# A change to a kernel

A Trainium2 kernel in raw Bass. Each change is traced through the code before it is run; then its result is given, and at the end why.

## The inputs

From the reference program:

~~~python
kernel_name = 'mk_adj_resnorm_d1_adj_r2_ec7791'
_drawn_inputs = setup_inputs
def setup_inputs(seed: int=0):
    np.random.seed(seed)
    _w = jnp.asarray
    def _rec_inputs():
        import jax
        import jax.numpy as jnp
        _gk = jax.random.key(seed)
        x = -9.806e-05 + 1 * jax.random.normal(jax.random.fold_in(_gk, 1), (4096, 64), jnp.float32)
        _a = jax.random.bernoulli(jax.random.fold_in(_gk, 2), 0.000488281, (4096, 4096))
        adj = _a.astype(jnp.int32)
        return (x, adj)
    x, adj = _rec_inputs()
    def _L0_gnn_setup():
        import jax, jax.numpy as jnp
        import numpy as np
        ALPHA = 0.2
        NEG_BIG = -9000000000000000.0
        key = jax.random.key(seed)
        k1, k2, k3, k4, k5 = jax.random.split(key, 5)
        N, M, F_in, F_out = (4096, 4096, 64, 64)
        item_embs = jax.random.normal(k1, (N, F_in), dtype=jnp.float32)
        entity_embs = jax.random.normal(k2, (M, F_in), dtype=jnp.float32)
        adj = jax.random.randint(k3, (N, M), 0, 2, dtype=jnp.int32)
        W = jax.random.normal(k4, (F_in, F_out), dtype=jnp.float32)
        a = jax.random.normal(k5, (2 * F_out, 1), dtype=jnp.float32)
        return {'item_embs': item_embs, 'entity_embs': entity_embs, 'adj': adj, 'W': W, 'a': a}
    _L0_gnn_all = _L0_gnn_setup()
    _L0_gnn_in = {k: v for k, v in _L0_gnn_all.items() if k in ('entity_embs', 'W', 'a')}
    del _L0_gnn_all
    return {'x': x, 'adj': adj, 'L0_gnn_entity_embs': _L0_gnn_in['entity_embs'], 'L0_gnn_W': _L0_gnn_in['W'], 'L0_gnn_a': _L0_gnn_in['a']}
def setup_inputs(seed=0):
    import zlib
    import numpy as np
    out = dict(_drawn_inputs(seed))
    spreads = {}
    factors = {}
    for name, (base, spread) in spreads.items():
        noise = np.random.default_rng([zlib.crc32(name.encode()), seed]).standard_normal(out[name].shape)
        drawn = base * np.exp(spread * noise) if base else spread * noise
        out[name] = jnp.asarray(drawn.astype(out[name].dtype))
    for name, factor in factors.items():
        out[name] = (out[name] * factor).astype(out[name].dtype)
    return out
~~~

## The kernel

This version passes the check below. Lines that stand in the diff are not repeated here, as marked.

~~~python
from contextlib import ExitStack
import concourse.bass as bass
from concourse import mybir
ALU = mybir.AluOpType
ACT = mybir.ActivationFunctionType
BF16 = mybir.dt.bfloat16
F32 = mybir.dt.float32
I32 = mybir.dt.int32
U16 = mybir.dt.uint16
AX_X = mybir.AxisListType.X
RMAX = bass.bass_isa.ReduceOp.max
P = 128
ALPHA = 0.2
EPS = 1e-5
WALL = 2.0 ** 90
LEVELS = 65000.0
WIDTHS = (512, 1024, 1024, 1024, 512)
def gat_layernorm(nc: bass.Bass, adj_t, x_rows, ent_rows, w_t, a_cols, out):
    F = w_t.shape[0]
    NJ, NI = P * ent_rows.shape[1], P * x_rows.shape[1]
    WIDTH = WIDTHS
    BLOCKS, IB = len(WIDTH), max(WIDTH)
    START = [sum(WIDTH[:b]) for b in range(BLOCKS)]
    TILES = NJ // P
    PAIRS = TILES // 2
    CH = IB // P
    C_ALL = NI // P
    FE = F + 2
    BANK = 512
    BC = 4
    LAG = 4
    RING = PAIRS + LAG + 3
    AHEAD = 2
    PEEL = LAG + 8
    PR = 4
    with ExitStack() as ctx:
        def sb(name, shape, dt):
# ... lines 38 to 54 stand in the diff
        ent3 = ent[:, :].rearrange("p (t f) -> p t f", f=FE)
        xr = sb("xr", [P, C_ALL, F], F32)
# ... lines 57 to 70 stand in the diff
        q = sb("q", [P, CH], F32)
# ... lines 72 to 78 stand in the diff
        uniform = sb("uniform", [P, CH, FE], F32)
        rden = sb("rden", [P, CH], F32)
        h = sb("h", [P, CH, F], F32)
        neg = sb("neg", [P, CH, F], F32)
        eneg = neg
        y = sb("y", [P, CH, F], F32)
        sq = neg
        mean = sb("mean", [P, CH], F32)
        var = sb("var", [P, CH], F32)
        rstd = sb("rstd", [P, CH], F32)
        wall_col = sb("wall_col", [P, 1], F32)
        half = sb("half", [P, CH], F32)
# ... lines 91 to 104 stand in the diff
        ident_zero = sem("ident_zero")
        ident_made = sem("ident_made")
        pad_made = sem("pad_made")
        wall_made = sem("wall_made")
        half_made = sem("half_made")
        wa_mm = sem("wa_mm")
        wa_made = sem("wa_made")
        sum_mm = sem("sum_mm")
        setup = sem("setup")
        ext_made = sem("ext_made")
        gext_made = sem("gext_made")
        sum_made = sem("sum_made")
        walls_made = sem("walls_made")
# ... lines 118 to 124 stand in the diff
        topT_made = sem("topT_made")
        col = sem("col")
        rows_mm = sem("rows_mm")
        rows_made = sem("rows_made")
        numer_copied = sem("numer_copied")
        numerT_made = sem("numerT_made")
        uniform_made = sem("uniform_made")
        fin = sem("fin")
# ... lines 133 to 155 stand in the diff
                    do(k, u)
                if k <= BLOCKS:
                    with eng.Fori(PEEL // 2, PAIRS // 2) as w:
                        do(k, w * 2)
                        do(k, w * 2 + 1, 1)
        def second(k, u, lag=LAG):
            early = isinstance(u, int) and u < lag
            b, v = (k - 2, u + PAIRS - lag) if early else (k - 1, u - lag)
            return (b, v) if 0 <= b < BLOCKS else None
        block = ctx.enter_context(nc.Block())
        @block.sync
        def _(sp):
            sp.dma_start(wt[:, :], w_t).then_inc(w_loaded, 16)
            sp.dma_start(ac[:, :], a_cols).then_inc(w_loaded, 16)
            sp.dma_start(ent_in, ent_rows).then_inc(ent_loaded, 16)
            def load(k, u, odd):
                if not (k == 0 and isinstance(u, int) and u < 2):
                    sp.wait_ge(walls_made, PAIRS * k + u - 1)
                w = WIDTH[k]
                src = adj_t[NJ * START[k]:NJ * (START[k] + w)].rearrange("(v p m) -> v p m", p=P, m=2 * w)
                src = src[bass.ds(u, 1)].rearrange("v p m -> (v p) m")
                sp.dma_start(adj_in[:, odd, 0:2 * w], src).then_inc(adj_loaded[odd], 16)
            load(0, 0, 0)
            load(0, 1, 1)
            load(0, 2, 0)
            load(0, 3, 1)
            sp.dma_start(xr[:, :, :], x_rows).then_inc(x_loaded, 16)
            for k in range(BLOCKS + 2):
                if k < BLOCKS:
                    with sp.Fori(2 if k == 0 else 0, 3 * PAIRS // 8) as w:
                        load(k, w * 2, 0)
                        load(k, w * 2 + 1, 1)
                if k >= 2:
                    b = k - 2
                    sp.wait_ge(fin, FINS * (b + 1))
                    here = slice(START[b] // P, (START[b] + WIDTH[b]) // P)
                    sp.dma_start(out[:, here, :], yout[:, 0:WIDTH[b] // P, :]).then_inc(out_stored, 16)
                if k < BLOCKS:
                    with sp.Fori(3 * PAIRS // 8, PAIRS // 2) as w:
                        load(k, w * 2, 0)
                        load(k, w * 2 + 1, 1)
            sp.wait_ge(out_stored, 16 * BLOCKS)
        @block.scalar
        def _(act):
# ... lines 200 to 228 stand in the diff
                    b, v = second(k, u, LAG + AHEAD)
# ... lines 230 to 242 stand in the diff
        def _(pool):
            nc.gpsimd.memset(ident[:, :], 0.0).then_inc(ident_zero, 1)
# ... lines 245 to 250 stand in the diff
            nc.gpsimd.partition_all_reduce(gext[:, :], ext[:, :], P, RMAX).then_inc(gext_made, 1)
            nc.gpsimd.tensor_copy(ent3[:, :, 0:F], ent_in).then_inc(ent_made, 1)
            pool.wait_ge(x_loaded, 16)
            nc.gpsimd.tensor_tensor(x_wa, xr[:, :, :], wa[:, 0, :].unsqueeze(1).to_broadcast([P, C_ALL, F]),
                                    ALU.mult).then_inc(x_wa_made, 1)
            def step(k, u, odd=None):
                odd = u % 2 if odd is None and isinstance(u, int) else (odd or 0)
                if k >= 2 and isinstance(u, int) and u == LAG:
                    b = k - 2
                    pool.wait_ge(sum_made, 1)
                    pool.wait_ge(col, COLS * (b + 1))
                    ch, c0 = WIDTH[b] // P, START[b] // P
                    nc.gpsimd.tensor_tensor(uniform[:, 0:ch, :],
# ... lines 264 to 288 stand in the diff
            n_setup = [0]
            def link(ins):
                n_setup[0] += 1
                ins.then_inc(setup, 1)
                dve.wait_ge(setup, n_setup[0])
            nc.vector.memset(wall_col[:, :], WALL).then_inc(wall_made, 1)
            nc.vector.memset(ones[:, :], 1.0).then_inc(ones_made, 1)
            dve.wait_ge(wa_mm, 1)
            nc.vector.tensor_copy(wa[:, :, :].rearrange("p s f -> p (s f)"), aux[:, 0:2 * F]).then_inc(wa_made, 1)
            dve.wait_ge(ent_loaded, 16)
            dve.wait_ge(wa_made, 1)
            link(nc.vector.tensor_tensor(ent_wa, ent_in, wa[:, 1, :].unsqueeze(1).to_broadcast([P, TILES, F]),
                                         ALU.mult))
            link(nc.vector.tensor_reduce(s2[:, :], ent_wa, AX_X, ALU.add))
# ... lines 303 to 310 stand in the diff
            link(nc.vector.reciprocal(sc[:, 2:3], sc[:, 1:2]))
            link(nc.vector.tensor_scalar(s2_lev[:, :], s2[:, :], gext[:, 1:2], sc[:, 2:3], ALU.add, ALU.mult))
            link(nc.vector.tensor_scalar(s2_lev[:, :], s2_lev[:, :], 1.0, None, ALU.add))
# ... lines 314 to 320 stand in the diff
                n = [COLS * b]
                def chain(ins):
                    n[0] += 1
                    ins.then_inc(col, 1)
                    dve.wait_ge(col, n[0])
                ch, c0 = WIDTH[b] // P, START[b] // P
                here = slice(c0, c0 + ch)
                dve.wait_ge(topT_made, b + 1)
                if b == 0:
                    dve.wait_ge(s1_made, 1)
                else:
                    dve.wait_ge(rows_mm, b)
                chain(nc.vector.tensor_reduce(q[:, 0:ch], aux[:, 0:WIDTH[b]].rearrange("p (c j) -> p c j", j=P), AX_X, ALU.max))
                chain(nc.vector.tensor_scalar(bare[:, here], q[:, 0:ch], 0.0, None, ALU.is_equal))
                chain(nc.vector.tensor_scalar(mu[:, 0:ch], q[:, 0:ch], sc[:, 1:2], gext[:, 1:2], ALU.mult, ALU.subtract))
# ... lines 336 to 344 stand in the diff
                    n[0] += 1
                    ins.then_inc(fin, 1)
                    if hold:
                        dve.wait_ge(fin, n[0])
                ch, c0 = WIDTH[b] // P, START[b] // P
                wide = [P, ch, F]
                xs = xr[:, c0:c0 + ch, :]
                if part == 0:
                    dve.wait_ge(numerT_made, b + 1)
                    dve.wait_ge(uniform_made, b + 1)
                    banks, per = ch // BC, BC * FE
                    tr = aux[:, 0:banks * BANK].rearrange("p (a r) -> p a r", r=BANK)[:, :, 0:per]
                    uni = uniform[:, 0:ch, :].rearrange("p (a c) f -> p a (c f)", a=banks)
                    chain(nc.vector.tensor_tensor(uni, tr, uni, ALU.add))
                    chain(nc.vector.reciprocal(rden[:, 0:ch].unsqueeze(2), uniform[:, 0:ch, F:F + 1]))
                    chain(nc.vector.tensor_tensor(h[:, 0:ch, :], uniform[:, 0:ch, 0:F], rden[:, 0:ch].unsqueeze(2).to_broadcast(wide),
                                                  ALU.mult))
                    if b == 0:
                        dve.wait_ge(x_loaded, 16)
                    chain(nc.vector.tensor_tensor(h[:, 0:ch, :], h[:, 0:ch, :], xs, ALU.add))
                    if b >= 1:
                        dve.wait_ge(out_stored, 16 * b)
                    chain(nc.vector.tensor_scalar(neg[:, 0:ch, :], h[:, 0:ch, :], 0.0, None, ALU.min), hold=False)
                if part == 1:
                    dve.wait_ge(eneg_made, b + 1)
                    chain(nc.vector.scalar_tensor_tensor(out=h[:, 0:ch, :], in0=h[:, 0:ch, :], scalar=0.0, in1=eneg[:, 0:ch, :],
                                                         op0=ALU.max, op1=ALU.add))
                    chain(nc.vector.scalar_tensor_tensor(out=h[:, 0:ch, :], in0=h[:, 0:ch, :], scalar=-1.0, in1=xs,
                                                         op0=ALU.add, op1=ALU.add))
                    chain(nc.vector.tensor_reduce(mean[:, 0:ch], h[:, 0:ch, :], AX_X, ALU.add))
                    chain(nc.vector.tensor_scalar(mean[:, 0:ch], mean[:, 0:ch], 1.0 / F, None, ALU.mult))
                    chain(nc.vector.tensor_tensor(y[:, 0:ch, :], h[:, 0:ch, :], mean[:, 0:ch].unsqueeze(2).to_broadcast(wide),
                                                  ALU.subtract), hold=False)
                if part == 2:
                    dve.wait_ge(sq_made, b + 1)
                    chain(nc.vector.tensor_reduce(var[:, 0:ch], sq[:, 0:ch, :], AX_X, ALU.add))
                    chain(nc.vector.tensor_scalar(var[:, 0:ch], var[:, 0:ch], 1.0 / F, EPS, ALU.mult, ALU.add), hold=False)
                if part == 3:
                    dve.wait_ge(rstd_made, b + 1)
                    chain(nc.vector.tensor_tensor(yout[:, 0:ch, :], y[:, 0:ch, :],
                                                  rstd[:, 0:ch].unsqueeze(2).to_broadcast(wide), ALU.mult), hold=False)
            def step(k, u, odd=None):
                g = PAIRS * k + u
                fixed = isinstance(u, int)
                odd = u % 2 if odd is None and fixed else (odd or 0)
                if 1 <= k <= BLOCKS and fixed and u == 0:
                    top_ends(k - 1)
                if k < BLOCKS:
                    dve.wait_ge(walls_made, g + 1)
                    first = fixed and u == 0
                    dst = top if first else level
                    if first and k >= 1:
                        dve.wait_ge(topf_made, k)
                    if not first and not (k == 0 and fixed and u == 1):
                        dve.wait_ge(top_made, (PAIRS - 1) * k + u - 1)
                    for t in range(2):
                        nc.vector.tensor_scalar(dst[:, t, 0:WIDTH[k]], slot(k, u, t, 1), 0.0, s2_lev[:, bass.ds(2 * u + t, 1)],
                                                ALU.is_equal, ALU.mult).then_inc(level_made, 1)
                sec = second(k, u)
                for t in range(2):
# ... lines 405 to 427 stand in the diff
                        nc.vector.tensor_tensor(now, now, level[:, :, 0:WIDTH[k]],
# ... lines 429 to 442 stand in the diff
            pe.wait_ge(w_loaded, 32)
            for n in range(2):
                mm = nc.tensor.matmul(aux[:, n * F:(n + 1) * F], ac[:, n:n + 1].to_broadcast([F, P]), wt[:, :],
                                      start=True, stop=True)
            mm.then_inc(wa_mm, 1)
            pe.wait_ge(ent_made, 1)
# ... lines 449 to 485 stand in the diff
                        at = c // BC * BANK + c % BC * FE
# ... lines 487 to 508 stand in the diff
def kernel(x, adj, L0_gnn_entity_embs, L0_gnn_W, L0_gnn_a):
    import numpy as np
    import concourse.bacc as bacc
    from concourse.bass_utils import run_bass_kernel_spmd
    x, adj, ent, w, a = (np.asarray(v) for v in (x, adj, L0_gnn_entity_embs, L0_gnn_W, L0_gnn_a))
    n_i, n_j = adj.shape
    f = w.shape[1]
    pairs = n_j // 256
    cut = [sum(WIDTHS[:b]) for b in range(len(WIDTHS) + 1)]
    assert cut[-1] == n_i
    arrays = {
        "adj_t": np.concatenate([adj[lo:hi].reshape(hi - lo, pairs, 2, 128).transpose(1, 3, 2, 0).reshape(-1)
                                 for lo, hi in zip(cut, cut[1:])]),
        "x_rows": x.reshape(n_i // 128, 128, f).transpose(1, 0, 2),
        "ent_rows": ent.reshape(n_j // 128, 128, f).transpose(1, 0, 2),
        "w_t": w.T,
        "a_cols": a.reshape(2, f).T,
    }
    arrays = {k: np.ascontiguousarray(v) for k, v in arrays.items()}
    nc = bacc.Bacc("TRN2", target_bir_lowering=False, num_devices=1)
    args = {k: nc.dram_tensor(k, v.shape, mybir.dt.from_np(v.dtype), kind="ExternalInput").ap()
            for k, v in arrays.items()}
    out = nc.dram_tensor("out", (128, n_i // 128, f), F32, kind="ExternalOutput").ap()
    gat_layernorm(nc, out=out, **args)
    r = run_bass_kernel_spmd(nc, [arrays], core_ids=[0])
    return r.results[0]["out"].transpose(1, 0, 2).reshape(n_i, f)
~~~

## The check

Each version is built for the chip and then run in the instruction-level simulator with its race detector on. The run must end, and the outputs must be finite and agree with the reference within bounds. A version can fail by a data race, a semaphore race, a deadlock, NaN or inf, wrong values, a read of memory that it has not written, or a refusal by the build. The simulator fills memory that was never written with NaN and refuses most reads of bytes that still belong to an earlier tile. The race detector takes semaphore waits and drains, with what follows from them, as order. Queue order serves between TensorE's matmuls and transposes, except in the row-tile case below; on another engine it does not order a compute instruction's write after an earlier compute instruction's read, whatever the distance. It also counts as data races, when nothing orders them, two engines on one PSUM bank and 32-partition quadrant, reads included; two matmuls from different row tiles of one tiling mode into one bank and quadrant; and two Pool instructions in which different Q7 cores both read or both write the same 16 partitions, the cores being counted from each operand's start partition. A wait on an engine's compute instruction covers its earlier compute instructions. Most reads of SBUF or PSUM bytes last written under another tensor's name are refused, padding included.

## Change 1, to the kernel above

~~~diff
--- before.py
+++ after.py
@@ -38,17 +38,17 @@
             return ctx.enter_context(nc.sbuf_tensor(name, shape, dt))
         def sem(name):
             return ctx.enter_context(nc.semaphore(name))
-        aux = ctx.enter_context(nc.psum_tensor("aux", [P, 4 * BANK], F32))
-        numer = [ctx.enter_context(nc.psum_tensor(f"numer{i}", [P, IB], F32)) for i in range(2)]
+        aux = ctx.enter_context(nc.psum_tensor("aux", [P, IB], F32))
+        shift = ctx.enter_context(nc.psum_tensor("shift", [P, 2, IB], F32))
+        numer = ctx.enter_context(nc.psum_tensor("numer", [P, IB], F32))
         adj_in = sb("adj_in", [P, 2, 2 * IB], I32)
         walls = sb("walls", [P, RING * 2 * IB], BF16)
         level = sb("level", [P, 2, IB], U16)
         top = sb("top", [P, 2, IB], U16)
         topf = sb("topf", [P, IB], F32)
-        row_a = sb("row_a", [P, 2, IB], F32)
-        row_b = sb("row_b", [P, 2, IB], F32)
+        s1_row = sb("s1_row", [P, NI], F32)
+        shift_rows = sb("shift_rows", [2, 2, IB], BF16)
         z = sb("z", [P, 4, IB], F32)
-        masked = sb("masked", [P, 2, IB], F32)
         prob = sb("prob", [P, PR, IB], F32)
         ZR = 4
         ent = sb("ent", [P, TILES * FE], F32)
@@ -57,14 +57,17 @@
         numer_sb = sb("numer_sb", [P, IB], F32)
         ident = sb("ident", [P, P], F32)
         ones = sb("ones", [P, P], F32)
+        ident_bf = sb("ident_bf", [P, P], BF16)
+        minus_ident = sb("minus_ident", [P, P], BF16)
+        ones_bf = sb("ones_bf", [2, P], BF16)
         wt = sb("wt", [F, F], F32)
         ac = sb("ac", [F, 2], F32)
         wa = sb("wa", [P, 2, F], F32)
         s2 = sb("s2", [P, TILES], F32)
-        s2_08 = sb("s2_08", [P, TILES], F32)
-        s2_02 = sb("s2_02", [P, TILES], F32)
+        s2_minus = sb("s2_minus", [P, TILES], F32)
         s2_lev = sb("s2_lev", [P, TILES], F32)
         s1 = sb("s1", [P, C_ALL], F32)
+        s1_08 = sb("s1_08", [P, C_ALL], F32)
         ext = sb("ext", [P, 2], F32)
         gext = sb("gext", [P, 2], F32)
         sc = sb("sc", [P, 4], F32)
@@ -72,7 +75,7 @@
         mu = sb("mu", [P, CH], F32)
         sm = sb("sm", [P, CH], F32)
         mx = sb("mx", [P, CH], F32)
-        col_a = sb("col_a", [P, CH], F32)
+        parts = sb("parts", [P, CH, 2], BF16)
         col_b = sb("col_b", [P, CH], F32)
         bare = sb("bare", [P, C_ALL], F32)
         ent_sum = sb("ent_sum", [P, FE], F32)
@@ -91,14 +94,16 @@
         yout = neg
         ent_in = prob[:, 0:2, :].rearrange("p t i -> p (t i)")[:, 0:TILES * F].rearrange("p (t f) -> p t f", f=F)
         ent_wa = z[:, 0:2, :].rearrange("p t i -> p (t i)")[:, 0:TILES * F].rearrange("p (t f) -> p t f", f=F)
-        x_wa = masked[:, :, :].rearrange("p t i -> p (t i)")[:, 0:C_ALL * F].rearrange("p (t f) -> p t f", f=F)
+        x_wa = prob[:, 2:4, :].rearrange("p t i -> p (t i)")[:, 0:C_ALL * F].rearrange("p (t f) -> p t f", f=F)
         adj_loaded = [sem(f"adj_loaded{i}") for i in range(2)]
         w_loaded = sem("w_loaded")
         ent_loaded = sem("ent_loaded")
         ent_made = sem("ent_made")
         x_wa_made = sem("x_wa_made")
         s1_made = sem("s1_made")
-        dve_masked = sem("dve_masked")
+        s1_mm = sem("s1_mm")
+        s1_row_made = sem("s1_row_made")
+        bf_made = sem("bf_made")
         x_loaded = sem("x_loaded")
         out_stored = sem("out_stored")
         ones_made = sem("ones_made")
@@ -118,7 +123,7 @@
         level_made = sem("level_made")
         top_made = sem("top_made")
         z_made = sem("z_made")
-        masked_made = sem("masked_made")
+        shift_made = sem("shift_made")
         prob_made = sem("prob_made")
         prob_used = sem("prob_used")
         topf_made = sem("topf_made")
@@ -133,23 +138,14 @@
         eneg_made = sem("eneg_made")
         sq_made = sem("sq_made")
         rstd_made = sem("rstd_made")
-        COLS = 7
+        COLS = 8
+        TOTAL = TILES * BLOCKS
+        NUMER_LAG = 3
         FINS = 13
         NEG_AT, Y_AT, VAR_AT = 5, 10, 12
         def slot(b, v, t=0, n=2):
             s = ((PAIRS * b + v) % RING) * (2 * IB)
             return walls[:, bass.ds(s + t * WIDTH[b], n * WIDTH[b])]
-        def masked_ready(eng, b, v, t, odd):
-            if b < BLOCKS - 1:
-                eng.wait_ge(masked_made, TILES * b + 2 * v + t + 1)
-                return
-            twos = (v - odd) // 2
-            if odd and t:
-                eng.wait_ge(dve_masked, twos + 1)
-            else:
-                eng.wait_ge(masked_made, TILES * b + twos * 3 + 2 * odd + t + 1)
-        def dves_own(b, t, odd):
-            return b == BLOCKS - 1 and odd == 1 and t == 1
         def steps(eng, do):
             for k in range(BLOCKS + 2):
                 for u in range(PEEL):
@@ -200,29 +196,32 @@
             def step(k, u, odd=None):
                 odd = u % 2 if odd is None and isinstance(u, int) else (odd or 0)
                 g = PAIRS * k + u
+                if 1 <= k <= BLOCKS and isinstance(u, int) and u == 0:
+                    w, i0 = WIDTH[k - 1], START[k - 1]
+                    act.wait_ge(s1_mm, k)
+                    nc.scalar.copy(s1_row[:, i0:i0 + w], aux[:, 0:w]).then_inc(s1_row_made, 1)
                 if 1 <= k <= BLOCKS and isinstance(u, int) and u == AHEAD + 3:
                     w = WIDTH[k - 1]
                     act.wait_ge(rows_mm, k)
-                    nc.scalar.copy(row_a[:, (k - 1) % 2, 0:w], aux[:, 0:w]).then_inc(rows_made, 1)
-                    nc.scalar.copy(row_b[:, (k - 1) % 2, 0:w], aux[:, IB:IB + w]).then_inc(rows_made, 1)
+                    nc.scalar.copy(shift_rows[:, (k - 1) % 2, 0:w], aux[0:2, 0:w]).then_inc(rows_made, 1)
                 if k >= 2 and isinstance(u, int):
                     b = k - 2
                     w, ch = WIDTH[b], WIDTH[b] // P
-                    if u == LAG + AHEAD + 2:
+                    if u == LAG + AHEAD + 1:
                         act.wait_ge(prob_used, TILES * (b + 1))
                         if b >= 1:
                             act.wait_ge(numerT_made, b)
-                        nc.scalar.copy(numer_sb[0:FE, 0:w], numer[b % 2][0:FE, 0:w]).then_inc(numer_copied, 1)
-                    if u == LAG + AHEAD + 3:
+                        nc.scalar.copy(numer_sb[0:FE, 0:w], numer[0:FE, 0:w]).then_inc(numer_copied, 1)
+                    if u == LAG + AHEAD + 4:
                         act.wait_ge(fin, FINS * b + NEG_AT)
                         nc.scalar.activation(eneg[:, 0:ch, :], neg[:, 0:ch, :], ACT.Exp).then_inc(eneg_made, 1)
-                    if u == LAG + AHEAD + 4:
+                    if u == LAG + AHEAD + 5:
                         act.wait_ge(fin, FINS * b + Y_AT)
                         nc.scalar.activation(sq[:, 0:ch, :], y[:, 0:ch, :], ACT.Square).then_inc(sq_made, 1)
                 if k < BLOCKS:
                     act.wait_ge(adj_loaded[odd], 16 * (PAIRS // 2 * k + 1) + 8 * (u - odd))
                     if k >= 2 or (k == 1 and not (isinstance(u, int) and u < RING - PAIRS)):
-                        act.wait_ge(masked_made, 2 * (g - RING + 1))
+                        act.wait_ge(shift_made, 2 * (g - RING + 1))
                     nc.scalar.activation(slot(k, u), adj_in[:, odd, 0:2 * WIDTH[k]], ACT.Relu,
                                          bias=wall_col[:, :], scale=-WALL).then_inc(walls_made, 1)
                 if second(k, u, LAG + AHEAD):
@@ -230,13 +229,15 @@
                     place = 2 * ((odd + LAG + AHEAD) % 2)
                     for t in range(2):
                         n = TILES * b + 2 * v + t
-                        masked_ready(act, b, v, t, (odd + LAG + AHEAD) % 2)
+                        act.wait_ge(z_made, n + 1)
                         if b == 0 and isinstance(v, int) and v == 0:
                             act.wait_ge(ent_made, 1)
+                        if b == 0 and isinstance(v, int) and v == 1:
+                            act.wait_ge(s1_made, 1)
                         if not (b == 0 and isinstance(v, int) and v < PR // 2):
                             act.wait_ge(prob_used, n + 1 - PR)
-                        nc.scalar.activation(prob[:, place + t, 0:WIDTH[b]], masked[:, t, 0:WIDTH[b]], ACT.Exp,
-                                             bias=s2_02[:, bass.ds(2 * v + t, 1)]).then_inc(prob_made, 1)
+                        nc.scalar.activation(prob[:, place + t, 0:WIDTH[b]], z[:, place + t, 0:WIDTH[b]], ACT.Exp,
+                                             bias=s2[:, bass.ds(2 * v + t, 1)]).then_inc(prob_made, 1)
             act.wait_ge(wall_made, 1)
             steps(act, step)
         @block.gpsimd
@@ -245,6 +246,10 @@
             pool.wait_ge(ident_zero, 1)
             nc.gpsimd.affine_select(out=ident[:, :], in_=ident[:, :], compare_op=ALU.not_equal, fill=1.0, base=0,
                                     pattern=[[-1, P]], channel_multiplier=1).then_inc(ident_made, 1)
+            pool.wait_ge(ident_made, 1)
+            nc.gpsimd.tensor_copy(ident_bf[:, :], ident[:, :]).then_inc(bf_made, 1)
+            nc.gpsimd.memset(ones_bf[:, :], 1.0).then_inc(bf_made, 1)
+            nc.gpsimd.tensor_scalar(minus_ident[:, :], ident[:, :], -1.0, None, ALU.mult).then_inc(bf_made, 1)
             nc.gpsimd.memset(ent3[:, :, F:FE], 1.0).then_inc(pad_made, 1)
             nc.gpsimd.memset(half[:, :], -0.5).then_inc(half_made, 1)
             pool.wait_ge(ext_made, 2)
@@ -264,25 +269,11 @@
                                             bare[:, c0:c0 + ch].unsqueeze(2).to_broadcast([P, ch, FE]),
                                             ent_sum[:, :].unsqueeze(1).to_broadcast([P, ch, FE]),
                                             ALU.mult).then_inc(uniform_made, 1)
-                if k >= 2 and isinstance(u, int) and u == LAG + 5:
+                if k >= 2 and isinstance(u, int) and u == LAG + 6:
                     b = k - 2
                     pool.wait_ge(fin, FINS * b + VAR_AT)
                     ch = WIDTH[b] // P
                     nc.gpsimd.tensor_tensor(rstd[:, 0:ch], var[:, 0:ch], half[:, 0:ch], ALU.pow).then_inc(rstd_made, 1)
-                if second(k, u):
-                    b, v = second(k, u)
-                    for t in range(2):
-                        n = TILES * b + 2 * v + t
-                        if dves_own(b, t, (odd + LAG) % 2):
-                            continue
-                        pool.wait_ge(z_made, n + 1)
-                        if b == 0 and isinstance(v, int) and v == 0:
-                            pool.wait_ge(s1_made, 1)
-                        if not (b == 0 and isinstance(v, int) and v == 0):
-                            pool.wait_ge(prob_made, n - 1)
-                        nc.gpsimd.tensor_tensor(masked[:, t, 0:WIDTH[b]], z[:, 2 * ((odd + LAG) % 2) + t, 0:WIDTH[b]],
-                                                slot(b, v, t, 1),
-                                                ALU.subtract).then_inc(masked_made, 1)
             steps(pool, step)
         @block.vector
         def _(dve):
@@ -303,8 +294,7 @@
             nc.vector.tensor_reduce(ext[:, 0:1], s2[:, :], AX_X, ALU.max).then_inc(ext_made, 1)
             link(nc.vector.tensor_scalar(s2_lev[:, :], s2[:, :], -1.0, None, ALU.mult))
             nc.vector.tensor_reduce(ext[:, 1:2], s2_lev[:, :], AX_X, ALU.max).then_inc(ext_made, 1)
-            nc.vector.tensor_scalar(s2_08[:, :], s2[:, :], 1.0 - ALPHA, None, ALU.mult)
-            link(nc.vector.tensor_scalar(s2_02[:, :], s2[:, :], ALPHA, None, ALU.mult))
+            link(nc.vector.tensor_scalar(s2_minus[:, :], s2[:, :], -(1.0 - ALPHA), None, ALU.mult))
             dve.wait_ge(gext_made, 1)
             link(nc.vector.tensor_tensor(sc[:, 0:1], gext[:, 0:1], gext[:, 1:2], ALU.add))
             link(nc.vector.tensor_scalar(sc[:, 1:2], sc[:, 0:1], 1e-6, 1.0 / LEVELS, ALU.max, ALU.mult))
@@ -314,7 +304,7 @@
             def top_ends(b):
                 dve.wait_ge(top_made, (PAIRS - 1) * (b + 1))
                 if b >= 1:
-                    dve.wait_ge(rows_mm, b)
+                    dve.wait_ge(topT_made, b)
                 w = WIDTH[b]
                 nc.vector.tensor_tensor(topf[:, 0:w], top[:, 0, 0:w], top[:, 1, 0:w], ALU.max).then_inc(topf_made, 1)
             def columns(b):
@@ -336,9 +326,10 @@
                 chain(nc.vector.tensor_tensor(sm[:, 0:ch], mu[:, 0:ch], s1[:, here], ALU.add))
                 chain(nc.vector.scalar_tensor_tensor(out=mx[:, 0:ch], in0=sm[:, 0:ch], scalar=ALPHA, in1=sm[:, 0:ch],
                                                      op0=ALU.mult, op1=ALU.max))
-                chain(nc.vector.tensor_tensor(col_a[:, 0:ch], s1[:, here], mx[:, 0:ch], ALU.subtract))
                 chain(nc.vector.scalar_tensor_tensor(out=col_b[:, 0:ch], in0=s1[:, here], scalar=ALPHA, in1=mx[:, 0:ch],
                                                      op0=ALU.mult, op1=ALU.subtract))
+                chain(nc.vector.tensor_copy(parts[:, 0:ch, 0], col_b[:, 0:ch]))
+                chain(nc.vector.tensor_tensor(parts[:, 0:ch, 1], col_b[:, 0:ch], parts[:, 0:ch, 0], ALU.subtract))
             def finish(b, part):
                 n = [FINS * b + {0: 0, 1: NEG_AT, 2: Y_AT, 3: VAR_AT}[part]]
                 def chain(ins, hold=True):
@@ -405,23 +396,15 @@
                     if sec:
                         b, v = sec
                         n = TILES * b + 2 * v + t
-                        if fixed and v == 0 and t == 0:
-                            dve.wait_ge(rows_made, 2 * (b + 1))
-                        mine = (odd + LAG) % 2
-                        if b == BLOCKS - 1 and not (fixed and v < ZR // 2):
-                            masked_ready(dve, b, v - ZR // 2, t, mine)
-                        elif not (b == 0 and fixed and v < ZR // 2):
-                            dve.wait_ge(masked_made, n + 1 - ZR)
+                        dve.wait_ge(shift_made, n + 1)
+                        if not (b == 0 and fixed and v < 2):
+                            dve.wait_ge(prob_made, n + 1 - ZR)
+                        cols = slice(START[b], START[b] + WIDTH[b])
                         nc.vector.scalar_tensor_tensor(out=z[:, 2 * ((odd + LAG) % 2) + t, 0:WIDTH[b]],
-                                                       in0=row_a[:, b % 2, 0:WIDTH[b]],
-                                                       scalar=s2_08[:, bass.ds(2 * v + t, 1)], in1=row_b[:, b % 2, 0:WIDTH[b]],
-                                                       op0=ALU.add, op1=ALU.max).then_inc(z_made, 1)
-                        if dves_own(b, t, mine):
-                            w = WIDTH[b]
-                            dve.wait_ge(z_made, n + 1)
-                            dve.wait_ge(prob_made, n - 1)
-                            nc.vector.tensor_tensor(masked[:, t, 0:w], z[:, 2 * mine + t, 0:w], slot(b, v, t, 1),
-                                                    ALU.subtract).then_inc(dve_masked, 1)
+                                                       in0=s1_row[:, cols],
+                                                       scalar=s2_minus[:, bass.ds(2 * v + t, 1)],
+                                                       in1=shift[:, t, 0:WIDTH[b]],
+                                                       op0=ALU.max, op1=ALU.add).then_inc(z_made, 1)
                     if t == 0 and k < BLOCKS and not first:
                         dve.wait_ge(level_made, 2 * (g + 1))
                         now = top[:, :, 0:WIDTH[k]]
@@ -429,14 +412,15 @@
                                                 ALU.max).then_inc(top_made, 1)
                 if 1 <= k <= BLOCKS and fixed and u == 1:
                     columns(k - 1)
-                if k >= 2 and fixed and LAG + 2 <= u <= LAG + 5:
-                    finish(k - 2, u - LAG - 2)
+                if k >= 2 and fixed and LAG + 3 <= u <= LAG + 6:
+                    finish(k - 2, u - LAG - 3)
                 if k == 0 and fixed and u == PEEL - 1:
                     dve.wait_ge(x_wa_made, 1)
                     nc.vector.tensor_reduce(s1[:, :], x_wa, AX_X, ALU.add).then_inc(s1_made, 1)
-                if k == 1 and fixed and u == LAG:
+                    dve.wait_ge(s1_made, 1)
+                    nc.vector.tensor_scalar(s1_08[:, :], s1[:, :], 1.0 - ALPHA, None, ALU.mult).then_inc(s1_made, 1)
                     dve.wait_ge(sum_mm, 1)
-                    nc.vector.tensor_copy(ent_sum[:, :], numer[1][:, 0:FE]).then_inc(sum_made, 1)
+                    nc.vector.tensor_copy(ent_sum[:, :], numer[:, 0:FE]).then_inc(sum_made, 1)
             steps(dve, step)
         @block.tensor
         def _(pe):
@@ -449,37 +433,69 @@
             pe.wait_ge(pad_made, 1)
             pe.wait_ge(ones_made, 1)
             for t in range(TILES):
-                mm = nc.tensor.matmul(numer[1][:, 0:FE], ones[:, :], ent3[:, t, :],
+                mm = nc.tensor.matmul(numer[:, 0:FE], ones[:, :], ent3[:, t, :],
                                       start=(t == 0), stop=(t == TILES - 1))
             mm.then_inc(sum_mm, 1)
             pe.wait_ge(ident_made, 1)
-            def step(k, u, odd=None):
-                fixed = isinstance(u, int)
-                odd = u % 2 if odd is None and fixed else (odd or 0)
+            pe.wait_ge(bf_made, 3)
+            def shift_less_wall(n):
+                b, t = n // TILES, n % 2
+                if n % TILES == 0:
+                    pe.wait_ge(rows_made, b + 1)
+                if n >= 2:
+                    pe.wait_ge(z_made, n - 1)
+                wall = slot(b, n % TILES // 2, t, 1)
+                for i in range(0, WIDTH[b], BANK):
+                    nc.tensor.matmul(shift[:, t, i:i + BANK], minus_ident[:, :], wall[:, i:i + BANK],
+                                     start=True, stop=False)
+                for i in range(0, WIDTH[b], BANK):
+                    mm = nc.tensor.matmul(shift[:, t, i:i + BANK], ones_bf[:, :], shift_rows[:, b % 2, i:i + BANK],
+                                          start=False, stop=True)
+                mm.then_inc(shift_made, 1)
+            def sums(n):
+                b, j = n // TILES, n % TILES
+                pe.wait_ge(prob_made, n + 1)
+                if n == 0:
+                    pe.wait_ge(sum_made, 1)
+                if j == 0 and b >= 1:
+                    pe.wait_ge(numer_copied, b)
+                for i in range(0, WIDTH[b], BANK):
+                    mm = nc.tensor.matmul(numer[0:FE, i:i + BANK], ent3[:, j, :], prob[:, n % PR, i:i + BANK],
+                                          start=j == 0, stop=j == TILES - 1)
+                mm.then_inc(prob_used, 1)
+            def step(k, u):
+                fixed = True
                 if 1 <= k <= BLOCKS and fixed and u == 0:
                     b = k - 1
                     pe.wait_ge(topf_made, b + 1)
-                    if b == 0:
-                        pe.wait_ge(wa_made, 1)
-                    if b >= 2:
-                        pe.wait_ge(fin, FINS * (b - 2) + 1)
+                    pe.wait_ge(s1_row_made, b + 1)
                     for c in range(WIDTH[b] // P):
                         mm = nc.tensor.transpose(aux[:, c * P:(c + 1) * P], topf[:, c * P:(c + 1) * P], ident[:, :])
                     mm.then_inc(topT_made, 1)
                 if 1 <= k <= BLOCKS and fixed and u == 1:
                     b = k - 1
                     pe.wait_ge(col, COLS * (b + 1))
-                    for n, c in enumerate((col_a, col_b)):
-                        for i in range(WIDTH[b] // P):
-                            mm = nc.tensor.matmul(aux[:, n * IB + i * P:n * IB + (i + 1) * P],
-                                                  c[:, i:i + 1].to_broadcast([P, P]), ident[:, :],
-                                                  start=True, stop=True)
+                    for i in range(WIDTH[b] // P):
+                        mm = nc.tensor.matmul(aux[0:2, i * P:(i + 1) * P], parts[:, i, :], ident_bf[:, :],
+                                              start=True, stop=True)
                     mm.then_inc(rows_mm, 1)
-                if k >= 2 and fixed and u == LAG + 1:
+                if k < BLOCKS and u == PEEL - 1:
+                    if k == 0:
+                        pe.wait_ge(s1_made, 2)
+                    if k >= 1:
+                        pe.wait_ge(rows_made, k)
+                    if k >= 2:
+                        pe.wait_ge(fin, FINS * (k - 2) + 1)
+                    for i in range(WIDTH[k] // P):
+                        c = START[k] // P + i
+                        mm = nc.tensor.matmul(aux[:, i * P:(i + 1) * P], s1_08[:, c:c + 1].to_broadcast([P, P]),
+                                              ident[:, :], start=True, stop=True)
+                    mm.then_inc(s1_mm, 1)
+                if k >= 2 and fixed and u == LAG + 3:
                     b = k - 2
                     pe.wait_ge(numer_copied, b + 1)
                     if k <= BLOCKS:
-                        pe.wait_ge(rows_made, 2 * k)
+                        pe.wait_ge(rows_made, k)
                     if b >= 1:
                         pe.wait_ge(fin, FINS * (b - 1) + 1)
                     for c in range(WIDTH[b] // P):
@@ -487,22 +503,12 @@
                         mm = nc.tensor.transpose(aux[:, at:at + FE], numer_sb[0:FE, c * P:(c + 1) * P],
                                                  ident[0:FE, 0:FE])
                     mm.then_inc(numerT_made, 1)
-                if second(k, u):
-                    b, v = second(k, u)
-                    first = fixed and v == 0
-                    last = fixed and v == PAIRS - 1
-                    for t in range(2):
-                        pe.wait_ge(prob_made, TILES * b + 2 * v + t + 1)
-                        if first and t == 0 and b >= 2:
-                            pe.wait_ge(numer_copied, b - 1)
-                        if first and t == 0 and b == 1:
-                            pe.wait_ge(sum_made, 1)
-                        for i in range(WIDTH[b] // BANK):
-                            mm = nc.tensor.matmul(numer[b % 2][0:FE, i * BANK:(i + 1) * BANK],
-                                                  ent[:, bass.ds((2 * v + t) * FE, FE)],
-                                                  prob[:, 2 * ((odd + LAG) % 2) + t, i * BANK:(i + 1) * BANK],
-                                                  start=first and t == 0, stop=last and t == 1)
-                        mm.then_inc(prob_used, 1)
+                for t in range(2):
+                    n = TILES * (k - 1) + 2 * (u - LAG) + t
+                    if 0 <= n < TOTAL:
+                        shift_less_wall(n)
+                    if 0 <= n - NUMER_LAG < TOTAL:
+                        sums(n - NUMER_LAG)
             for k in range(BLOCKS + 2):
                 for u in range(PAIRS if k <= BLOCKS else PEEL):
                     step(k, u)
~~~

### Trace

1. Hunks in order.
 - PSUM: `aux` shrinks to [P, IB], `shift` [P, 2, IB] is new, and `numer` becomes one tensor.
 - SBUF: `row_a`, `row_b`, `masked`, `s2_08`, `s2_02` and `col_a` go; `s1_row`, `shift_rows`, `ident_bf`, `minus_ident`, `ones_bf`, `s2_minus`, `s1_08` and `parts` come. `x_wa` moves into `prob[:, 2:4]`.
 - Semaphores: `s1_mm`, `s1_row_made`, `bf_made` and `shift_made` are new; the masked ones go. COLS becomes 8.
 - Act: copies `s1_row` at u=0 and `shift_rows` at u=5; copies `numer` at u=7; Exp reads `z` with bias `s2`.
 - Pool: makes three bf16 constants and loses the subtract.
 - DVE: `s2_minus`, `parts`, z from `shift`, `finish` at u=7..10, and `s1_08` plus the sum copy at (0, 11).
 - PE: `shift_less_wall`, `sums`, rows of two partitions, and s1 rows at u=11, all unrolled.

2. Space and constants. NJ=4096 gives TILES=32, PAIRS=16, LAG=4, RING=23 and PEEL=12. PSUM per partition is 4 KiB + 8 KiB + 4 KiB = 16 KiB, exactly eight banks. SBUF drops 24 KiB of rows and adds 16 KiB + 4 KiB and small constants, so it does not grow.

3. Operands. z takes `in0=s1_row` from SBUF and `in1=shift` from PSUM. That is one PSUM tensor input, which the Trainium skill's PSUM page allows on VectorE. `minus_ident`/`wall`, `ones_bf`/`shift_rows` and `parts`/`ident_bf` are all bf16 pairs. Each matmul writes at most 512 fp32 columns and crosses no bank: the 512-wide outputs start at multiples of `BANK`, and the narrower ones lie inside one bank. In `shift_less_wall` each bank has its own start=True matmul before its start=False one, so the wall and the shift add up.

4. Values. max(0.8·s1, −0.8·s2) + 0.2·s1 − mx − wall + s2 equals leaky(s1+s2) − mx − wall. `parts` holds a bf16 head and remainder of `col_b`, and the ones matmul adds them. The chain in `columns` counts q, bare, mu, sm, mx, col_b and two parts: 8, as COLS says. The arithmetic closes.

5. Is `x_wa` in `prob[:, 2:4]` overwritten early? Act writes those slots first at v=1, after `act.wait_ge(s1_made, 1)`, which follows DVE's reduction of `x_wa`. Closed. Slots 0 and 1 are guarded by `ent_made` and, for DVE's earlier read, by `z_made`.

6. Is a wall overwritten while PE reads it? Act waits `shift_made >= 2 * (g - RING + 1)`. For g=23 that is 2, which covers tiles 0 and 1 of slot 0. PE's first read of a block waits `rows_made`, an Act copy queued after all of that block's walls. Closed.

7. Uses of `aux` at k=0 and 1. (0, 11): PE waits `s1_made >= 2`, which covers DVE's earlier copy of `wa`. (1, 0): `s1_row_made >= 1` precedes the transposes. (1, 1): `col >= 8` covers DVE's reads of `aux` before the row matmuls. (1, 11): `rows_made >= 1`. Ordered.

8. Progress at (1, 1). Does DVE reach `columns(0)`? `second(1, 1)` gives b=-1 and so None: no z, hence no wait on `shift_made`. DVE reaches `columns(0)`, `col` reaches 8, PE makes the rows, Act copies them at (1, 5), and PE at (1, 4) receives `rows_made >= 1`. Block 0's shifts begin with n=0.

9. Middle of k=1. At (1, u) PE issues n = 2(u−4)+t, so at (1, 15) it issues 22 and 23. DVE's z at (1, 15) has v=11, n=22 and 23, the same indices. `sums(20)` at PE (1, 15) needs `prob_made >= 21`, which Act makes at (2, 0), v=10. Act there first needs `s1_mm >= 2`, issued at PE (1, 11). No cycle so far.

10. k=2, u=0. DVE calls `top_ends(1)` at the start of its step, so `topf_made` rises before any z of that step. PE takes it and `s1_row_made >= 2`, transposes, then issues shifts n = 32+2(0−4)+t = 24 and 25. `shift_made` can then reach 26. `sums(21)` and `sums(22)` need Act at (2, 0) and (2, 1). Act's prob 22 at (2, 1) needs z 22, made by DVE at (1, 15). PE can leave this step.

11. k=2, u=1, PE side. Before its tile loop, PE has `pe.wait_ge(col, COLS * (b + 1))` with b=1, so `col >= 16`. Only after that wait and the row matmuls does the loop call `shift_less_wall(n)` with n = 32+2(1−4)+t = 26 and 27. While PE waits there, `shift_made` is at most 26.

12. k=2, u=1, DVE side. The order in `step` is: level, then `for t in range(2)` with z and the top maximum, and after that loop `if 1 <= k <= BLOCKS and fixed and u == 1: columns(k - 1)`. `second(2, 1)` is early: b=0, v = 1+16−4 = 13. For t=0, n=26 and the line is `dve.wait_ge(shift_made, n + 1)`, that is 27.

13. Does anything else raise either count? `shift_made` rises only in `shift_less_wall`, on PE's one in-order stream. `col` rises only in `columns`, on DVE. `columns(0)` leaves `col` at 8; the increments 9 to 16 come from `columns(1)`, behind DVE's wait for 27. PE needs 16 before it can supply the 27th increment. Each waits for the other, whatever the timing of Act, Pool or the DMAs.

14. Could the old order have hidden this? The removed z waited on `rows_made` and masked counts, none of which needed a PE step at the same index. The new z consumes a PE product of the very step whose head waits for the end of DVE's step. At k=1 the cycle is absent only because no z exists there.

15. Remaining places. At (k, 5), `sums(32(k−1))` waits `numer_copied`; Act's copy at (k, 7) needs z only up to 32(k−1)+1 before it, and those shifts have been issued, so that wait can be met. `finish` part 0 waits `numerT_made`; PE's transposes at u=7 precede that step's shifts, but the waits before them, on `numer_copied`, `rows_made` and an older block's `fin`, need nothing that DVE issues after its z wait of that step, so no similar cycle arises. K=2 matmuls beside K=128 ones both start at row 0 and run in one queue; no race is seen there. Pool's loop bodies are now empty; the printed lines show no refusal from that.

16. Weighing. The layouts, values and buffer reuse traced close, and nothing found fails before k=2. The cycle at (2, 1), with PE on `col >= 16` and DVE on `shift_made >= 27`, is certain on every schedule. The forecast is a deadlock early in the third pass of the pipeline, before any output block is stored.

Verdict before the run: it deadlocks (chance of passing: 3 in 100).

### Result

The version deadlocked.

~~~text
DeadlockException: Deadlock detected!
simulate(): machine quiescent with 41 timeline(s) still parked — deadlock:
  core 0 I-1481: parked on SemWait { wait: SyncWait { sync_type: semaphore, id: 140, ant_name: Some("fin"), wait_mode: sem_ge_imm, wait_value: Some(12), wait_reg: None }, receive_overhead_ns: 35 }
  core 0 I-2003: parked on SemWait { wait: SyncWait { sync_type: semaphore, id: 129, ant_name: Some("shift_made"), wait_mode: sem_ge_imm, wait_value: Some(27), wait_reg: None }, receive_overhead_ns: 11 }
  core 0 I-3433: parked on SemWait { wait: SyncWait { sync_type: semaphore, id: 134, ant_name: Some("col"), wait_mode: sem_ge_imm, wait_value: Some(16), wait_reg: None }, receive_overhead_ns: 29 }
~~~

## Trying a fix

Steps 11 to 13 found it: DVE (I-2003) wants `shift_made` 27 before `columns(1)`, PE (I-3433) wants `col` 16 before shift 26. Pool's `fin` 12 (I-1481) follows. With DVE's order kept, PE must issue the step's shifts first; moving its row matmuls leaves DVE's order intact.

~~~diff
--- before.py
+++ after.py
@@ -473,11 +473,4 @@
                         mm = nc.tensor.transpose(aux[:, c * P:(c + 1) * P], topf[:, c * P:(c + 1) * P], ident[:, :])
                     mm.then_inc(topT_made, 1)
-                if 1 <= k <= BLOCKS and fixed and u == 1:
-                    b = k - 1
-                    pe.wait_ge(col, COLS * (b + 1))
-                    for i in range(WIDTH[b] // P):
-                        mm = nc.tensor.matmul(aux[0:2, i * P:(i + 1) * P], parts[:, i, :], ident_bf[:, :],
-                                              start=True, stop=True)
-                    mm.then_inc(rows_mm, 1)
                 if k < BLOCKS and u == PEEL - 1:
                     if k == 0:
@@ -510,4 +503,11 @@
                     if 0 <= n - NUMER_LAG < TOTAL:
                         sums(n - NUMER_LAG)
+                if 1 <= k <= BLOCKS and fixed and u == 1:
+                    b = k - 1
+                    pe.wait_ge(col, COLS * (b + 1))
+                    for i in range(WIDTH[b] // P):
+                        mm = nc.tensor.matmul(aux[0:2, i * P:(i + 1) * P], parts[:, i, :], ident_bf[:, :],
+                                              start=True, stop=True)
+                    mm.then_inc(rows_mm, 1)
             for k in range(BLOCKS + 2):
                 for u in range(PAIRS if k <= BLOCKS else PEEL):
~~~

At (2, 1) PE now issues shifts 26 and 27; `sums(24)` needs only Act's prob 24 at (2, 2), from z 24. DVE reaches `columns(1)`, `col` reaches 16, and `rows_mm` rises before Act's copy at (2, 5), which PE needs at (2, 4). `aux` has no other use between, and no count changes. The later waits at u=5 to 11 trace free of cycles; the remaining risk is a race or value fault in blocks not yet reached. Chance of passing: 85 in 100.

The patched version passed the check.

The pass confirms the cure: shifts 26 and 27 precede the `col` wait, and all of change 1 stays; the patched version was not run on a chip. The price is that the row matmuls at (2, 1) now also queue behind `sums(24)`, hence Act's prob 24. DVE's reads of the transposes in `aux`, in `columns(1)`, still come before the row matmuls, by the `col` wait.

## Why change 1 failed

The rule comes from the code: each engine's stream is in order and neither count has another source, so a wait at the head of a step holds back all that the step issues later. A chip would hang too; the Trainium skill's page on debugging hangs lists an unsatisfiable set of semaphore waits as a cause. In the first kernel z waited on `rows_made` and masked counts, available before PE's step of the same index.

The trace in hindsight. Steps 11 to 13 decided it, and they hold.

Recounted: shifts 24 and 25 at (2, 0), 26 and 27 at (2, 1); `columns` chains 8; `sums(20)` needs Act's v = 10 at (2, 0).

The failing run stops before step 15's waits on `numer_copied` and `numerT_made`; it was built with the empty Pool loop bodies and had already issued K=2 matmuls at k = 1. The patched version keeps those lines, so its pass settles for the checker the empty Pool loop bodies, the K=2 matmuls beside K=128, and the waits on `numer_copied` and `numerT_made`. It settles nothing about the chip.

To carry over. When one engine starts to consume, step by step, a product of another engine, list for each pipeline step the waits that the producer's stream passes before it issues that product and check that none needs work which the consumer issues after its own wait for that product. Do this at every step where both pipeline stages are active; here it fails at (2, 1), while (1, 1) has no z.
